# A change to a kernel

A Trainium2 kernel in raw Bass. Each change is traced through the code before it is run; then its result is given, and at the end why.

## The inputs

The reference program's inputs, by name, type and shape:

~~~text
L0_attn_a_x: float32 [2, 2048, 128]
L0_attn_a_Wq: float32 [128, 128]
L0_attn_a_bq: float32 [128]
L0_attn_a_Wk: float32 [128, 128]
L0_attn_a_bk: float32 [128]
L0_attn_a_Wv: float32 [128, 128]
L0_attn_a_bv: float32 [128]
L0_attn_a_Wo: float32 [128, 128]
L0_attn_a_bo: float32 [128]
L0_attn_b_W_up: float32 [128, 128]
L0_attn_b_W_v: float32 [128, 128]
L0_attn_b_W_proj: float32 [128, 128]
L0_attn_b_identity: float32 [128]
L0_attn_b_W_scan_raw: float32 [128, 128]
L0_ffn_Wg: float32 [128, 16]
L0_ffn_w1: float32 [16, 128, 512]
L0_ffn_w2: float32 [16, 512, 128]
~~~

## The kernel

This version passes the check below. Parts that the changes do not touch are left out, as marked.

~~~python
import concourse.bass as bass
from concourse import mybir
from contextlib import ExitStack
fp32 = mybir.dt.float32
bf16 = mybir.dt.bfloat16
i32 = mybir.dt.int32
ALU = mybir.AluOpType
ACT = mybir.ActivationFunctionType
AX = mybir.AxisListType
P = 128
B, T, D = 2, 2048, 128
N = B * T
H = 16
HD = D // H
NT = N // P
EPS = 1e-5
MASKED = -1e30
LEAST = -3e38
SPREAD = (3.4445, -4.7750, 2.0315)
SETTLE = (15 / 8, -10 / 8, 3 / 8)
E_ = 16
F = 512
CAP = (N + E_ - 1) // E_
ROW = D + 4
IDENTITY, GATE, MEAN, RSTD = range(D, ROW)
QUARTERS = 4
JQ = NT // QUARTERS
KEPT = E_ // 2
# ... lines 29 to 34 stand in the diff
    def then(self, instruction):
        self.n += 1
        instruction.then_inc(self.semaphore, 1)
        self.engine.wait_ge(self.semaphore, self.base + self.n)
def stage_semaphores(nc, cx, prefix):
    taken = []
    cx.callback(nc.all_engine_barrier)
    cx.callback(nc.clear_and_free_semaphores, taken)
    def take(name):
        taken.append(nc.alloc_semaphore(name=prefix + name))
        return taken[-1]
    return take
def finish_stats(nc, steps, st, tmp, mean, var):
    mean_a, m2_a, mean_b, m2_b = st[:, :, 1], st[:, :, 2], st[:, :, 4], st[:, :, 5]
    s, d, m2, dd = (tmp[:, k, :] for k in range(4))
    nc.vector.tensor_tensor(s, mean_a, mean_b, ALU.add)
    nc.vector.tensor_tensor(m2, m2_a, m2_b, ALU.add)
    steps.then(nc.vector.tensor_tensor(d, mean_a, mean_b, ALU.subtract))
    steps.then(nc.vector.tensor_tensor(dd, d, d, ALU.mult))
    nc.vector.tensor_scalar(mean, s, 0.5, None, ALU.mult)
    steps.then(nc.vector.tensor_scalar(m2, m2, 1.0 / D, EPS, ALU.mult, ALU.add))
    return nc.vector.scalar_tensor_tensor(out=var, in0=dd, scalar=0.25, in1=m2, op0=ALU.mult, op1=ALU.add)
def project(nc, c, x, Wq, bq, Wk, bk, Wv, bv, Wo, bo, Wscan, Wg, q_parts, k_parts):
    CH = 512
    NCH = N // CH
    TC = CH // P
    NB = NT // B
    with ExitStack() as cx:
        def sb(name, shape, dt=fp32):
            return cx.enter_context(nc.sbuf_tensor(name, shape, dt))
        def ps(name, shape=(P, CH)):
            return cx.enter_context(nc.psum_tensor(name, list(shape), fp32))
        sem = stage_semaphores(nc, cx, "project_")
        W_nat = sb("W_nat", [P, 4, D])
        W_T = sb("W_T", [P, 3, D])
        bias_cols = sb("bias_cols", [P, 2])
        bv_rows = sb("bv_rows", [P, D])
        st = sb("st", [P, NT, 6])
        tmp = sb("tmp", [P, 4, NT])
        mean, var, std, rstd = (sb(n, [P, NT]) for n in ("mean", "var", "std", "rstd"))
        centred = [sb(f"centred{u}", [P, TC, D]) for u in range(2)]
        xn = [sb(f"xn{u}", [P, TC, D]) for u in range(2)]
        xnT = [sb(f"xnT{u}", [P, CH]) for u in range(2)]
        full = [sb(f"full{u}", [P, 2, CH]) for u in range(2)]
        rest = [sb(f"rest{u}", [P, 2, CH]) for u in range(2)]
        parts = [sb(f"parts{k}", [P, 2, 3, CH], bf16) for k in range(4)]
        squares = sb("squares", [P, D])
        norm = sb("norm", [P, 3])
        ones = sb("ones_f", [P, P])
        Wg_nat = sb("Wg_nat", [P, E_])
        bo_col = sb("bo_col", [P, 1])
        bo_wide = sb("bo_wide", [P, P])
        bo_gate = sb("bo_gate", [P, E_])
        psT, psG = ps("psT"), ps("psG")
        psQK = [[ps(f"psQK{u}{a}") for a in range(2)] for u in range(2)]
        psV = [ps(f"psV{u}") for u in range(2)]
        x_loaded = [sem(f"x_loaded{b}") for b in range(B)]
# ... lines 92 to 105 left out
        def _(sp):
# ... lines 107 to 116 left out
            sp.dma_start(bv_rows[:], bv.rearrange("(a d) -> a d", a=1).broadcast_to([P, D])).then_inc(b_loaded, 16)
            sp.dma_start(c.bo_rows[:], bo.rearrange("(a d) -> a d", a=1).broadcast_to([P, D])).then_inc(b_loaded, 16)
# ... lines 119 to 128 left out
        def _(pool):
            for t, value in ((c.ident, 0.0), (c.ident_b, 0.0), (c.causal, 0.0), (c.select, 0.0),
# ... lines 131 to 133 left out
            for m in (c.ident, c.ident_b):
# ... lines 135 to 154 left out
            def normalise(ch, u):
# ... lines 156 to 158 left out
                nc.gpsimd.tensor_tensor(centred[u][:], c.X[sl], mean[sl].unsqueeze(2).broadcast_to([P, TC, D]),
                                        ALU.subtract).then_inc(centred_done, 1)
                pool.wait_ge(centred_done, ch + 1)
                nc.gpsimd.tensor_tensor(xn[u][:], centred[u][:], rstd[sl].unsqueeze(2).broadcast_to([P, TC, D]),
# ... lines 163 to 174 left out
        def _(dve):
            dve.sem_inc(v_done, 2)
# ... lines 177 to 197 left out
            with dve.Fori(0, NCH // 4) as it:
                for k in range(4):
# ... lines 200 to 212 left out
                    nc.vector.tensor_tensor(c.V[:, :, bass.ds(ch, 1), :, :].rearrange("p h c i d -> p (c i) h d"),
                                            psV[u][:].rearrange("p (i h d) -> p i h d", i=TC, h=H),
                                            bv_rows[:].rearrange("p (h d) -> p h d", h=H).unsqueeze(1)
                                            .broadcast_to([P, TC, H, HD]), ALU.add).then_inc(v_done, 1)
# ... lines 217 to 221 left out
            nc.vector.tensor_tensor(c.X_gate[:], psG[:].rearrange("p (t e) -> p t e", e=E_),
                                    std[:].unsqueeze(2).broadcast_to([P, NT, E_]), ALU.mult).then_inc(gate_made, 1)
# ... lines 224 to 229 left out
            nc.vector.tensor_tensor(c.X_gate[:], c.X_gate[:], bo_gate[:].unsqueeze(1).broadcast_to([P, NT, E_]), ALU.add)\
# ... lines 231 to 234 left out
        def _(act):
            act.sem_inc(xT_copied, 2)
            act.sem_inc(full_done, 4)
            act.sem_inc(rest_done, 4)
# ... lines 239 to 263 left out
        def _(pe):
            pe.sem_inc(xT_in_psum, 2)
            pe.sem_inc(v_in_psum, 2)
            pe.sem_inc(lo_pool, 2)
            for k in range(4):
                pe.sem_inc(stored[k], 32)
# ... lines 270 to 309 left out
def constants(nc, cx, c):
# ... lines 311 to 313 left out
    c.ident_b = sb("ident_b", [P, P], bf16)
    c.X = sb("X", [P, NT, D])
# ... lines 316 to 320 left out
    c.X_gate = sb("X_gate", [P, NT, E_])
    c.front = sb("front", [P, NT * D])
    c.A_out = c.front[:].rearrange("p (i s d) -> p i s d", i=NT // B, s=B * H)
    c.v2 = c.front[:].rearrange("p (c j d) -> p c j d", c=SC, j=CW)
    c.weight = sb("weight", [P, NT, E_])
    c.token = sb("token", [P, NT])
    c.trash = sb("trash", [P, NT])
# ... lines 328 to 340 left out
def attend(nc, c, q_parts, k_parts, max_dram, dispatched, w1):
    NH = B * H
    NQ = T // P
    G = 4
    QW = T // G
    SCALE = HD ** -0.5
    R = 3
# ... lines 348 to 351 left out
    GP = G // 2
# ... lines 353 to 355 left out
    for g in range(G):
        kts, diagonal_kts = list(range(4 * g)), list(range(4 * g, 4 * g + 4))
        tiles = [(i, ck) for ck in range(g) for i in range(4 * g, 4 * g + 4)]
        diagonal_tiles = [(i, g) for i in range(4 * g + 3, 4 * g - 1, -1)]
        for count in DIAGONALS[g]:
            for own, below, order in ((kts, diagonal_kts, STEPS), (tiles, diagonal_tiles, MAXES)):
                batch = [own.pop(0) for _ in range(4 - count)] + [below.pop(0) for _ in range(count)]
                order += [(g, kt) for kt in batch] if order is STEPS else batch
    NS = len(STEPS)
    NBATCH = NS // 4
    MIDDLE = 2
    GROUP_END = {g: sum(4 * f + 4 for f in range(g + 1)) // 4 - 1 for g in range(G)}
# ... lines 368 to 376 left out
    with ExitStack() as cx:
# ... lines 378 to 381 left out
        sem = stage_semaphores(nc, cx, "attend_")
# ... lines 383 to 396 left out
        ps_max = [ps(f"ps_max{u}") for u in range(R)]
# ... lines 398 to 436 left out
        def _(sp):
# ... lines 438 to 454 left out
            def blank_slots(s):
                sp.dma_start(dispatched[bass.ds(s * BLANK, BLANK), :].rearrange("(p j) w -> p j w", p=P),
                             c.blank[:].unsqueeze(1).broadcast_to([P, BLANK // P, ROW])).then_inc(blanked, 16)
# ... lines 458 to 485 left out
        def _(pool):
# ... lines 487 to 498 left out
            def prepare_expert_layers():
# ... lines 500 to 502 left out
                nc.gpsimd.iota(c.weight[:], pattern=[[0, NT], [-1, E_]], base=E_, channel_multiplier=0,
                               allow_small_or_imprecise_dtypes=True).then_inc(moe_made, 1)
                for t, base in ((c.token, 0), (c.trash, 2 * N)):
                    nc.gpsimd.iota(t[:], pattern=[[P, NT]], base=base, channel_multiplier=1,
# ... lines 507 to 511 left out
            def add_output_bias(first):
                tiles = slice(first, first + BIAS_TILES)
                nc.gpsimd.tensor_tensor(c.X[:, tiles, :], c.X[:, tiles, :],
                                        c.bo_rows[:].unsqueeze(1).broadcast_to([P, BIAS_TILES, D]), ALU.add)
# ... lines 516 to 522 left out
            def normalise(s, p):
                pool.wait_ge(inv_done, s)
                nc.gpsimd.tensor_tensor(c.A_out[:, :, bass.ds(s - 1, 1), :].rearrange("p i s d -> p i (s d)"),
                                        raw[p][:, :, 0:HD], inv[p][:].unsqueeze(2).broadcast_to([P, NQ, HD]), ALU.mult)\
                  .then_inc(normalised, 1)
            def section(s, j, r, p, exp, nxt):
# ... lines 529 to 538 left out
                if 0 < s <= NT // BIAS_TILES:
# ... lines 540 to 546 left out
        def _(dve):
            dve.sem_inc(max_reduced, AHEAD)
# ... lines 549 to 555 left out
            def section(s, j, r, p, exp, nxt):
                first = s <= 0
                r1 = (r + 1) % R
                for k, (i, ck) in enumerate(MAXES if nxt else []):
                    dve.wait_ge(max_scored, (s + 1) * NS + (k + 1))
                    scores, out = ps_max[(k + r1) % R], chunk_max[r1][:, i, ck:ck + 1]
# ... lines 562 to 577 left out
        def _(act):
            act.preload_act_table_set("natural_log_exp_and_others")
            act.sem_inc(normalised, 2)
# ... lines 581 to 624 left out
        def _(pe):
# ... lines 626 to 634 left out
            def score_for_max(s, j, r, p, k):
# ... lines 636 to 639 left out
                last = nc.tensor.matmul(ps_max[(k + r) % R][:, 0:w], Q[r][rows, i * P:(i + 1) * P],
# ... lines 641 to 643 left out
            def mask_scores(r, p, k, half):
# ... lines 645 to 647 left out
                last = nc.tensor.matmul(ps_s[(k + r) % R][:, q0:q0 + HALF], c.causal[rows, 0, half, :], c.ident_b[rows, rows],
# ... lines 649 to 651 left out
            def mask_for_max(r, p, k, half):
                k0 = MAXES[k][0] % 4 * P + half * HALF
                rows = rows_of(p, HALF)
                last = nc.tensor.matmul(ps_max[(k + r) % R][:, k0:k0 + HALF], c.causal[rows, 1, half, :],
                                        c.ident_b[rows, rows], start=False, stop=half == 1)
# ... lines 657 to 681 left out
                    if nxt:
                        mask_for_max(r1, 1 - p, k, half)
            def products(s, r, n):
                g = STEPS[4 * n][0]
                odd = g % 2 == 1
                first, last_batch = (any(STEPS[4 * n + q][1] == kt for q in range(4)) for kt in (0, 4 * g + 3))
                if first and not odd:
                    wait(pe, o_copied, s * GP + g // 2)
                if n == 0:
                    pe.wait_ge(v_staged, s + 1)
                pe.wait_ge(exp_done, s * NS + 4 * (n + 1))
                cols = slice(0, 32) if odd else slice(VW, VW + 32)
                for q in range(4):
                    kt = STEPS[4 * n + q][1]
                    q0 = max(0, kt - 4 * g) * P if n else 0
                    src = probs[:, n % 3 * 4 + q, q0:] if n else probs0[:, q, :]
                    last = nc.tensor.matmul(ps_o[32 * q:32 * q + 32, q0:], Vp[r][:, kt, cols], src,
                                            start=first and not odd, stop=last_batch and odd)
                last.then_inc(pv_done, 1)
            def combine(s, gp, tiles, misc):
                pe.wait_ge(o_copied, s * GP + (gp + 1))
                wait(pe, misc_read, misc)
                for t in tiles:
                    last = nc.tensor.matmul(comb5[:, gp, :, t, :], O_sb[gp][:, t * P:(t + 1) * P],
                                            c.select[:].rearrange("p (o w) -> p o w", o=2), start=True, stop=True)
                if t == 3:
                    last.then_inc(combined, 1)
            def turn_rows(s, r, f, misc):
                pe.wait_ge(neg_max_split, s * 4 + 2 * (f + 1))
                wait(pe, misc_read, misc)
                nc.tensor.transpose(rows_ps, neg_max_b[r][:, f].rearrange("p a i -> p (a i)"), c.ident_b[:])\
                  .then_inc(rows_in_psum, 1)
            def between(s, j, r, k, exp, nxt):
                first = s == 0
                j1, r1 = following(j, r)
                def misc(name):
                    return reads(s, name, nxt)
                if not exp:
                    if k == TURN_FIRST:
                        turn_rows(0, 0, 0, 0)
                    return
                if k == TURN_SECOND:
                    turn_rows(s, r, 1, misc("rows1"))
                    if not first:
                        products(s - 1, (r - 1) % R, NBATCH - 1)
                elif k % 4 == MIDDLE:
                    products(s, r, k // 4 - 1)
                if k in COMBINE_LAST and not first:
                    combine(s - 1, GP - 1, range(0, 2) if k == COMBINE_LAST[0] else range(2, 4), misc("comb"))
                if k == TURN_FIRST and nxt:
                    turn_rows(s + 1, r1, 0, misc("rows0"))
                if k in COMBINE_FIRST:
                    combine(s, 0, range(0, 2) if k == COMBINE_FIRST[0] else range(2, 4), misc("end"))
            def section(s, j, r, p, exp, nxt):
                for k in range(NS):
                    scores(s, j, r, p, k, exp, nxt)
# ... lines 738 to 744 stand in the diff
    NCH = J // TC
# ... lines 746 to 752 stand in the diff
            return cx.enter_context(nc.sbuf_tensor(f"{name}_{n}", shape, dt))
        def ps(n, shape):
            return cx.enter_context(nc.psum_tensor(f"{name}_{n}", shape, fp32))
        sem = stage_semaphores(nc, cx, f"{name}_")
        st = sb("st", [P, J, 6])
        tmp = sb("tmp", [P, 4, J])
        var, log_var = (sb(n, [P, J]) for n in ("var", "log_var"))
        aT = [sb(f"aT{u}", [P, TC * P]) for u in range(2)]
        rows = sb("rows", [P, J, ROW])
        x = rows[:, :, 0:D]
        rstd = rows[:, :, RSTD]
        best = sb("best", [P, J])
        work = sb("work", [P, J, E_])
        expd = sb("expd", [P, J, E_])
        rank = sb("rank", [P, J])
        onehot = sb("onehot", [P, J + 1, E_])
        totals = [sb(f"totals{q}", [P, E_, JQ]) for q in range(QUARTERS)]
        earlier = [sb(f"earlier{q}", [P, E_, JQ]) for q in range(QUARTERS)]
        place = sb("place", [P, J, E_])
        small = sb("small", [P, 4, J])
        slot_i = sb("slot_i", [P, J], i32)
        w1_sb = sb("w1", [P, E_ - KEPT, F])
        w2_sb = sb("w2", [P, E_, FT, D])
        d_sb = sb("d", [P, J, ROW])
        to_row = [sb(f"to_row{u}", [P, S2], i32) for u in range(2)]
        dT = [t[:, 0:CAP] for t in aT]
        xs = [sb(f"xs{k}", [P, S2, D]) for k in range(3)]
        y = [sb(f"y{u}", [P, S2, D]) for u in range(2)]
        hT = [c.front[:, u * FT * CAP:(u + 1) * FT * CAP].rearrange("p (f s) -> p f s", f=FT) for u in range(2)]
        A_pol, Y_pol, Z_pol = aT[0][:, CAP:CAP + D], aT[0][:, CAP + D:], aT[1][:, CAP:CAP + D]
        polar_ident = {step: sb(f"polar_ident{k}", [P, D]) for k, step in enumerate(dict.fromkeys(polar_steps))}
        psD = [ps(f"psD{u}", [P, 512]) for u in range(2)]
        psH = [ps(f"psH{u}", [P, 1024]) for u in range(2)]
        psY = [ps(f"psY{u}", [P, 512]) for u in range(2)]
        psT = [t[:, 0:TC * P] for t in psH]
        logits = [psH[q % 2][:, 512:512 + JQ * E_].rearrange("p (j e) -> p j e", e=E_) for q in range(QUARTERS)]
        counts = psD[1][:].rearrange("p (j e) -> p j e", e=E_)
        polar_ps = [psD[u][:, CAP:] for u in range(2)]
        made, filled = sem("made"), sem("filled")
        a_in_psum, aT_copied, a_out_in_psum, x_ready = (
            sem(n) for n in ("a_in_psum", "aT_copied", "a_out_in_psum", "x_ready"))
        stats, steps_done = sem("stats"), sem("steps")
        var_ready, var_log, rstd_ready = (sem(n) for n in ("var_ready", "var_log", "rstd_ready"))
        xs_ready, logits_in_psum = sem("xs_ready"), sem("logits_in_psum")
        chosen, scaled, exp_done, counts_in_psum, counted = (sem(n) for n in ("chosen", "scaled", "exp_done", "counts_in_psum", "counted"))
        slots_ready, scattered = sem("slots_ready"), sem("scattered")
        w_loaded = sem("w_loaded")
        d_loaded = [sem(f"d_loaded{k}") for k in range(E_ // 2 + 1)]
        d_in_psum, d_copied, h_in_psum, h_act, h_dve, y_in_psum, y_done, ids_done = (
            sem(n) for n in ("d_in_psum", "d_copied", "h_in_psum", "h_act", "h_dve", "y_in_psum", "y_done", "ids_done"))
        y_sent = [sem(f"y_sent{u}") for u in range(2)]
        polar_made, A_in_psum, A_copied, AA_in_psum, Z_done, Y_done, S_in_psum, S_copied = (
            sem(n) for n in ("polar_made", "A_in_psum", "A_copied", "AA_in_psum", "Z_done", "Y_done", "S_in_psum",
                             "S_copied"))
        block = cx.enter_context(nc.Block())
        def wait(engine, semaphore, value):
            if value > 0:
                engine.wait_ge(semaphore, value)
        def quarter(q):
            return slice(q * JQ, (q + 1) * JQ)
        def chunks_of(q):
            return range(q * CQ, (q + 1) * CQ)
        def load_of(e):
            return e if e < 2 else e // 2 + 1
        @block.sync
        def _(sp):
            for e in range(0, E_, 2):
                sp.dma_start(w2_sb[:, e:e + 2, :, :].rearrange("p e f m -> p (e f) m"),
                             w2[e:e + 2, :, :].rearrange("e (f p) m -> p (e f) m", p=P)).then_inc(w_loaded, 16)
            for e in range(KEPT, E_, 2):
                sp.dma_start(w1_sb[:, e - KEPT:e - KEPT + 2, :], w1[e:e + 2, :, :].rearrange("e m f -> m e f"))\
                  .then_inc(w_loaded, 16)
            for q in range(QUARTERS):
                sp.wait_ge(x_ready, (q + 1) * CQ)
                sp.dma_start(routed.rearrange("(j p) d -> p j d", p=P)[:, quarter(q), :], x[:, quarter(q), :])\
                  .then_inc(filled, 16)
            sp.wait_ge(scattered, 16 * J)
            for e in (0, 1, *range(2, E_, 2)):
                more = 1 if e < 2 else 2
                sp.dma_start(d_sb[:, e * S2:(e + more) * S2, :],
                             dispatched[first_row + e * CAP:first_row + (e + more) * CAP, :]
                             .rearrange("(s p) w -> p s w", p=P)).then_inc(d_loaded[load_of(e)], 16)
            if follow is not None:
                for u in range(2):
                    sp.wait_ge(y_sent[u], E_ // 2 * S2 * 16)
                follow(sp)
        @block.gpsimd
        def _(pool):
            nc.gpsimd.memset(onehot[:, 0, :], 0.0).then_inc(made, 1)
            nc.gpsimd.tensor_copy(rows[:, :, IDENTITY], c.token[:]).then_inc(made, 1)
            for step in polar_ident:
                nc.gpsimd.tensor_scalar(polar_ident[step][:], c.ident[:], step[0], None, ALU.mult).then_inc(polar_made, 1)
            pool.wait_ge(made, 2)
            for q in range(QUARTERS):
                pool.wait_ge(x_ready, (q + 1) * CQ)
                pool.wait_ge(rstd_ready, q + 1)
                pool.wait_ge(slots_ready, 2 * (q + 1))
                for j in range(q * JQ, (q + 1) * JQ):
                    pool.indirect_dma_start(dispatched, bass.IndirectOffsetOnAxis(ap=slot_i[:, j:j + 1], axis=0),
                                            rows[:, j, :], None).then_inc(scattered, 16)
            pool.wait_ge(filled, 16 * QUARTERS)
            for e in range(E_):
                pool.wait_ge(ids_done, e + 1)
                for s in range(S2):
                    pool.wait_ge(y_done, e * S2 + s + 1)
                    row_of = bass.IndirectOffsetOnAxis(ap=to_row[e % 2][:, s:s + 1], axis=0)
                    sent = pool.indirect_dma_start(routed, row_of, y[e % 2][:, s, :], None, bounds_check=N - 1,
                                                   oob_is_err=False)
                    sent.then_inc(y_sent[e % 2], 16)
            for u in range(2):
                pool.wait_ge(y_sent[u], E_ // 2 * S2 * 16)
        @block.vector
        def _(dve):
            steps = Steps(dve, steps_done)
            def choose(q):
                tiles = quarter(q)
                per_token = [P, JQ, E_]
                dve.wait_ge(logits_in_psum, (q + 1) * CQ)
                if q:
                    dve.wait_ge(exp_done, q)
                steps.then(nc.vector.tensor_tensor(expd[:, tiles], logits[q], c.X_gate[:, tiles], ALU.add))
                steps.then(nc.vector.tensor_reduce(best[:, tiles], expd[:, tiles], axis=AX.X, op=ALU.max))
                best_b = best[:, tiles].unsqueeze(2).broadcast_to(per_token)
                steps.then(nc.vector.tensor_tensor(work[:, tiles], expd[:, tiles], best_b, ALU.is_equal))
                nc.vector.tensor_tensor(expd[:, tiles], expd[:, tiles], best_b, ALU.subtract)
                steps.then(nc.vector.tensor_tensor(work[:, tiles], work[:, tiles], c.weight[:, tiles], ALU.mult))
                steps.then(nc.vector.tensor_reduce(rank[:, tiles], work[:, tiles], axis=AX.X, op=ALU.max))
                nc.vector.tensor_tensor(onehot[:, 1 + q * JQ:1 + (q + 1) * JQ, :], c.weight[:, tiles],
                                        rank[:, tiles].unsqueeze(2).broadcast_to(per_token), ALU.is_equal)\
                  .then_inc(chosen, 1)
            def statistics(q):
                tiles = quarter(q)
                for ch in chunks_of(q):
                    part = slice(ch * TC, (ch + 1) * TC)
                    dve.wait_ge(a_out_in_psum, ch + 1)
                    nc.vector.tensor_tensor(x[:, part, :], psY[ch % 2][:].rearrange("p (i d) -> p i d", d=D),
                                            c.X[:, part, :], ALU.add).then_inc(x_ready, 1)
                    dve.wait_ge(x_ready, ch + 1)
                    for j in range(ch * TC, (ch + 1) * TC):
                        nc.vector.bn_stats(st[:, j:j + 1, :], x[:, j:j + 1, :]).then_inc(stats, 1)
                dve.wait_ge(stats, (q + 1) * JQ)
                finish_stats(nc, steps, st[:, tiles, :], tmp[:, :, tiles], rows[:, tiles, MEAN], var[:, tiles])\
                  .then_inc(var_ready, 1)
            def assign(q):
                tiles = quarter(q)
                mine = onehot[:, 1 + q * JQ:1 + (q + 1) * JQ, :]
                dve.wait_ge(counted, q + 1)
                if q:
                    steps.then(nc.vector.tensor_tensor(totals[q][:, :, 0], totals[q][:, :, 0], earlier[q - 1][:, :, JQ - 1],
                                                       ALU.add))
                steps.then(nc.vector.tensor_tensor_scan(out=earlier[q][:].rearrange("p e j -> p (e j)"),
                                                        data0=c.restart[:].rearrange("p e j -> p (e j)"),
                                                        data1=totals[q][:].rearrange("p e j -> p (e j)"), initial=0.0,
                                                        op0=ALU.mult, op1=ALU.add))
                steps.then(nc.vector.tensor_tensor(place[:, tiles], counts[:, tiles],
                                                   earlier[q][:].rearrange("p e j -> p j e"), ALU.add))
                dve.wait_ge(rstd_ready, q + 1)
                nc.vector.tensor_tensor(expd[:, tiles], expd[:, tiles],
                                        rstd[:, tiles].unsqueeze(2).broadcast_to([P, JQ, E_]), ALU.mult).then_inc(scaled, 1)
# ... lines 912 to 922 left out
                nc.vector.tensor_copy(slot_i[:, tiles], dest).then_inc(slots_ready, 1)
                dve.wait_ge(exp_done, q + 1)
                steps.then(nc.vector.tensor_reduce(total, work[:, tiles], axis=AX.X, op=ALU.add))
                nc.vector.reciprocal(rows[:, tiles, GATE], total).then_inc(slots_ready, 1)
# ... lines 927 to 937 left out
            def polar(i):
                if i >= len(polar_steps):
                    return
                _, b, a2 = polar_steps[i]
                dve.wait_ge(polar_made, len(polar_ident))
                dve.wait_ge(A_copied, i + 1)
                nc.vector.scalar_tensor_tensor(out=Z_pol, in0=A_pol, scalar=b, in1=polar_ident[polar_steps[i]][:],
# ... lines 945 to 949 left out
            for i in range(early):
# ... lines 951 to 953 left out
            for e in range(E_):
# ... lines 955 to 958 left out
                if e == 0:
                    polar(early)
# ... lines 961 to 965 left out
                polar(early + e + 1)
                dve.wait_ge(y_in_psum, e + 1)
                for s in range(S2):
                    own, gate = d_sb[:, e * S2 + s, 0:D], d_sb[:, e * S2 + s, GATE:GATE + 1]
                    gated = nc.vector.scalar_tensor_tensor(out=y[u][:, s, :], in0=psY[u][:, s * D:(s + 1) * D],
# ... lines 971 to 973 left out
        def _(act):
# ... lines 975 to 1013 left out
            for i in range(early):
# ... lines 1015 to 1018 left out
            for e in range(E_):
                i = early + e
# ... lines 1021 to 1028 left out
                                     ACT.Relu)\
                  .then_inc(h_act, 1)
                if i in beside_experts:
                    copy_pair(i)
        @block.tensor
        def _(pe):
            def turn_source(q):
                for ch in chunks_of(q):
                    if ch >= 2:
                        pe.wait_ge(aT_copied, ch - 1)
                    for i in range(TC):
                        last = nc.tensor.transpose(psT[ch % 2][:, i * P:(i + 1) * P], source(ch * TC + i), c.ident[:])
                    last.then_inc(a_in_psum, 1)
            def gate(q):
                if q >= 2:
                    pe.wait_ge(chosen, q - 1)
                for ch in chunks_of(q):
                    pe.wait_ge(aT_copied, ch + 1)
                    first = ch % CQ * TC
                    for i in range(TC):
                        last = nc.tensor.matmul(logits[q][:, first + i, :], aT[ch % 2][:, i * P:(i + 1) * P], c.W_gate[:],
                                                start=True, stop=True)
                    last.then_inc(logits_in_psum, 1)
            def project(q):
                for ch in chunks_of(q):
                    if ch >= 2:
                        pe.wait_ge(x_ready, ch - 1)
                    for i in range(TC):
                        last = nc.tensor.matmul(psY[ch % 2][:, i * D:(i + 1) * D], aT[ch % 2][:, i * P:(i + 1) * P],
                                                c.W_out[:], start=True, stop=True)
                    last.then_inc(a_out_in_psum, 1)
            def count(q):
                mine = slice(q * JQ * E_, (q + 1) * JQ * E_)
                pe.wait_ge(chosen, q + 1)
                nc.tensor.matmul(psD[0][:, mine], c.ones[:], onehot[:, q * JQ:(q + 1) * JQ, :]
                                 .rearrange("p j e -> p (j e)"), start=True, stop=True).then_inc(counts_in_psum, 1)
                nc.tensor.matmul(psD[1][:, mine], c.up_to[:], onehot[:, 1 + q * JQ:1 + (q + 1) * JQ, :]
                                 .rearrange("p j e -> p (j e)"), start=True, stop=True).then_inc(counts_in_psum, 1)
            pe.wait_ge(made, 1)
            turn_source(0)
            for q in range(QUARTERS):
                gate(q)
                project(q)
                if q + 1 < QUARTERS:
                    turn_source(q + 1)
                count(q)
            pe.wait_ge(slots_ready, 2 * QUARTERS)
            def square(i):
                wait(pe, S_copied, i)
                nc.tensor.matmul(polar_ps[i % 2][:, 0:D], c.S[:, 0, :], c.S[:, 0, :], start=True, stop=True)\
                  .then_inc(A_in_psum, 1)
            def square_again(i):
                pe.wait_ge(A_copied, i + 1)
                nc.tensor.matmul(polar_ps[i % 2][:, 0:D], A_pol, A_pol, start=True, stop=True).then_inc(AA_in_psum, 1)
            def next_pair(i):
                pe.wait_ge(Y_done, i + 1)
                nc.tensor.matmul(polar_ps[i % 2][:, 0:D], c.S[:, 1, :], Y_pol, start=True, stop=True)
# ... lines 1086 to 1093 stand in the diff
                pe.wait_ge(xs_ready, e + 1)
                if e >= 2:
                    pe.wait_ge(d_copied, e - 1)
                    if early + e - 2 in beside_experts:
                        pe.wait_ge(S_copied, early + e - 1)
                for s in range(S2):
                    last = nc.tensor.transpose(psD[e % 2][:, s * P:(s + 1) * P], xs[e % 3][:, s, :], c.ident[:])
                last.then_inc(d_in_psum, 1)
            def up(e):
                pe.wait_ge(d_copied, e + 1)
                if e >= 2:
                    pe.wait_ge(h_act, e - 1)
                    pe.wait_ge(h_dve, e - 1)
                i = early + e
                if i in beside_experts:
                    square(i)
                own = c.w1[:, e, :] if e < KEPT else w1_sb[:, e - KEPT, :]
                for f in range(FT):
                    if f == FT // 2 and i in beside_experts:
                        square_again(i)
                    last = nc.tensor.matmul(psH[e % 2][:, f * CAP:(f + 1) * CAP], own[:, f * P:(f + 1) * P],
                                            dT[e % 2], start=True, stop=True)
                    if f % 2:
                        last.then_inc(h_in_psum, 1)
                if i in beside_experts:
                    next_pair(i)
            def down(e):
                pe.wait_ge(h_act, e + 1)
                pe.wait_ge(h_dve, e + 1)
                if e >= 2:
                    pe.wait_ge(y_done, (e - 1) * S2)
                for s in range(S2):
                    for f in range(FT):
                        last = nc.tensor.matmul(psY[e % 2][:, s * D:(s + 1) * D], hT[e % 2][:, f, s * P:(s + 1) * P],
                                                w2_sb[:, e, f, :], start=f == 0, stop=f == FT - 1)
                last.then_inc(y_in_psum, 1)
            pe.wait_ge(w_loaded, 16 * (E_ + E_ - KEPT) // 2)
            turn(0)
            turn(1)
            up(0)
            for e in range(E_):
                if e + 2 < E_:
                    turn(e + 2)
                if e + 1 < E_:
                    up(e + 1)
                down(e)
LANES = 4
W_LANE = D // LANES
SHIFTS = [1 << k for k in range(T.bit_length() - 1)]
RMS_EPS = 1e-8
SHIFT_MOVES = 4
def scan_tensors(nc, cx, c):
    def sb(name, shape, dt=fp32):
        return cx.enter_context(nc.sbuf_tensor(name, shape, dt))
    c.q = sb("q", [P, SC, CW, D])
    c.L = [sb(f"L{ch}", [P, CW, D]) for ch in range(SC)]
# ... lines 1150 to 1154 left out
    sem = stage_semaphores(nc, cx, "scan_items_")
# ... lines 1156 to 1160 left out
def shift_in(sp, c, ch, shift):
    left, own = c.L[ch], c.q[:, ch]
    first = ch % (SC // B) == 0
    before = None if first else c.q[:, ch - 1]
# ... lines 1165 to 1170 left out
    else:
        n = shift // P
        moves = []
        for rows in (slice(0, P // 2), slice(P // 2, P)):
            source = c.ident_rows[rows].unsqueeze(1).broadcast_to([P // 2, n, D])
# ... lines 1176 to 1181 left out
    for to, source in moves:
        sp.dma_start(to, source).then_inc(c.l_loaded[ch], 16)
def lane_product(nc, c, ch, l):
    return nc.gpsimd.tensor_tensor(
        c.lane_products[ch % 2][:, l].rearrange("p (j m) d -> p j m d", m=LANES),
        c.L[ch][:, :, l * W_LANE:(l + 1) * W_LANE].unsqueeze(2).broadcast_to([P, CW, LANES, W_LANE]),
# ... lines 1188 to 1191 left out
def scan_inputs(nc, c, W_up, W_v, W_proj, identity):
    with ExitStack() as cx:
# ... lines 1194 to 1197 left out
        sem = stage_semaphores(nc, cx, "scan_inputs_")
        W_nat = sb("Wb_nat", [P, 3, D])
        W_T = sb("Wb_T", [P, 2, D])
        st = sb("st_b", [P, NT, 6])
        tmp = sb("tmp_b", [P, 4, NT])
        mean, var, log_var, rstd, std, shift = (
            sb(n, [P, NT]) for n in ("mean_b", "var_b", "log_var_b", "rstd_b", "std_b", "shift_b"))
        psT, psQ, psV = ps("psT_b"), ps("psQ_b"), ps("psV_b")
        psG = cx.enter_context(nc.psum_tensor("psG_b", [P, NT * E_], fp32))
# ... lines 1207 to 1217 left out
        def _(sp):
            for m, w in enumerate((W_up, W_v, W_proj)):
                sp.dma_start(W_nat[:, m, :], w).then_inc(w_loaded, 16)
            sp.dma_start(c.ident_rows[:], identity.rearrange("(a d) -> a d", a=1).broadcast_to([P, D]))\
# ... lines 1222 to 1227 left out
        def _(pool):
# ... lines 1229 to 1234 left out
        def _(dve):
# ... lines 1236 to 1269 left out
            nc.vector.tensor_tensor(c.X_gate[:], psG[:].rearrange("p (t e) -> p t e", e=E_),
                                    std[:].unsqueeze(2).broadcast_to([P, NT, E_]), ALU.mult).then_inc(gate_made, 1)
# ... lines 1272 to 1274 left out
        def _(act):
# ... lines 1276 to 1314 left out
        def _(pe):
# ... lines 1316 to 1345 left out
def scan(nc, c):
    LA, LW, CE = LANES, W_LANE, CW * D
    NS = len(SHIFTS)
    G = NS * SC
# ... lines 1350 to 1353 left out
    with ExitStack() as cx:
# ... lines 1355 to 1358 left out
        sem = stage_semaphores(nc, cx, "scan_")
# ... lines 1360 to 1371 left out
        psU, psS = ps("psU", CE // 2), ps("psS", CE // 2)
        scores = psS[:, P:2 * P].rearrange("p (r m) -> p r m", m=LA)
        part_done, x_new, gated = sem("part_done"), sem("x_new"), sem("gated")
# ... lines 1375 to 1382 left out
        def chunks(engine, section):
# ... lines 1384 to 1388 left out
            for k in range(LAG):
                section(G + k, NS, k, False)
# ... lines 1391 to 1393 left out
        def reached(g, lag):
            return not isinstance(g, int) or 0 <= g - lag < G
        @block.sync
        def _(sp):
            for s in range(NS - 1):
                for ch in range(SC):
                    sp.wait_ge(x_new, s * SC + ch + 1)
                    shift_in(sp, c, ch, SHIFTS[s + 1])
        @block.gpsimd
        def _(pool):
# ... lines 1404 to 1411 left out
            for ch in range(SC):
                pool.wait_ge(x_new, G - SC + ch + 1)
# ... lines 1414 to 1416 left out
        def _(dve):
            def section(g, s, ch, head):
# ... lines 1419 to 1423 left out
                if reached(g, 3):
                    dve.wait_ge(rs_done, g - 2)
                    nc.vector.tensor_tensor(psZ[:].rearrange("p (r d) -> p r d", d=LW),
                                            psZ[:].rearrange("p (r d) -> p r d", d=LW),
                                            rs[:].rearrange("p j l -> p (j l)").unsqueeze(2)
                                            .broadcast_to([P, ROWS, LW]), ALU.mult).then_inc(z_done, 1)
                    dve.wait_ge(z_done, g - 2)
                    nc.vector.tensor_tensor(c.q[:, (ch - 3) % SC].rearrange("p j d -> p (j d)"), psZ[:],
                                            c.L[(ch - 3) % SC][:].rearrange("p j d -> p (j d)"), ALU.add)\
                      .then_inc(x_new, 1)
                if reached(g, 1):
# ... lines 1435 to 1437 left out
                    nc.vector.tensor_tensor(shifted[:], scores, best[:].unsqueeze(2).broadcast_to([P, LA * CW, LA]),
# ... lines 1439 to 1444 left out
                    for half in range(2):
                        rows = slice(half * ROWS // 2, (half + 1) * ROWS // 2)
                        dve.wait_ge(v_in_psum, (g - 1) * 2 + (half + 1))
                        nc.vector.tensor_tensor(weighted[v][:, rows],
                                                expd[:, :, rows].rearrange("p l r -> p r l").unsqueeze(3)
                                                .broadcast_to([P, ROWS // 2, LA, LW]),
                                                psV[:, half * CE // 2:(half + 1) * CE // 2]
                                                .rearrange("p (r d) -> p r d", d=LW).unsqueeze(2)
                                                .broadcast_to([P, ROWS // 2, LA, LW]), ALU.mult).then_inc(weighed, 1)
# ... lines 1454 to 1460 left out
            dve.wait_ge(x_new, G)
        @block.scalar
        def _(act):
            def section(g, s, ch, head):
# ... lines 1465 to 1469 left out
                def copy_u(half):
                    cols = slice(half * CE // 2, (half + 1) * CE // 2)
                    act.wait_ge(u_in_psum, g * 2 + (half + 1))
                    nc.scalar.activation(c.UT[u][:, cols], psU[:], ACT.Copy).then_inc(uT_copied, 1)
# ... lines 1474 to 1509 left out
        def _(pe):
            def section(g, s, ch, head):
                u, v = ch % 2, 1 - ch % 2
                def sum_scores():
                    pe.wait_ge(p_done, g)
                    products = lane_products[v][:].rearrange("p l r d -> p (l r) d")
                    for d in range(PART, LW):
                        nc.tensor.matmul(psS[:, 0:P], products[:, :, d], c.ident[:], start=d == PART, stop=False,
                                         is_transpose=True)
                    pe.wait_ge(part_done, g)
                    nc.tensor.matmul(psS[:, 0:P], part_scores[:], c.ident[:], start=False, stop=True, is_transpose=True)\
                      .then_inc(sT_in_psum, 1)
                def turn_scores():
                    pe.wait_ge(sT_copied, g)
                    wait(pe, shifted_done, g - 1)
                    nc.tensor.transpose(psS[:, P:2 * P], scores_T[:], c.ident[:]).then_inc(s_in_psum, 1)
                def sum_z(tiles):
                    for j in tiles:
                        for m in range(LA):
                            last = nc.tensor.matmul(psZT[:, j * P:(j + 1) * P], weighted[u][:, j * LA + m, :, :].rearrange("p l d -> p (l d)"), c.ident[:],
                                                    start=m == 0, stop=m == LA - 1, is_transpose=True)
                    if tiles[-1] in (HC - 1, CW - 1):
                        last.then_inc(zT_in_psum, 1)
                def turn_z(half):
                    pe.wait_ge(zT_copied, (g - 2) * 2 + (half + 1))
                    for j in range(half * HC, (half + 1) * HC):
                        last = nc.tensor.transpose(psZ[:, j * D:(j + 1) * D], zT[:, j * P:(j + 1) * P], c.ident[:])
                    last.then_inc(z_in_psum, 1)
                def sum_u(half):
                    wait(pe, uT_copied, g * 2 + half)
                    for j in range(half * HC, (half + 1) * HC):
                        for k, t in enumerate((c.L[ch][:, j, :], c.q[:, ch, j, :])):
                            last = nc.tensor.matmul(psU[:, j % HC * P:(j % HC + 1) * P], t, c.ident[:], start=k == 0,
                                                    stop=k == 1, is_transpose=True)
                    last.then_inc(u_in_psum, 1)
                if reached(g, 1):
                    sum_scores()
                if reached(g, 2):
                    pe.wait_ge(weighed, g * 2 - 2)
                    wait(pe, zT_copied, (g - 2) * 2)
                    sum_z(range(0, HC // 2))
                if reached(g, 1):
                    turn_scores()
                if reached(g, 2):
                    sum_z(range(HC // 2, HC))
                    sum_z(range(HC, CW))
                if head:
                    pe.wait_ge(c.l_loaded[ch], s * (16 * SHIFT_MOVES) + 16 * SHIFT_MOVES)
                    sum_u(0)
                if reached(g, 2):
                    wait(pe, x_new, g - 2)
                    turn_z(0)
                    turn_z(1)
                if head:
                    sum_u(1)
                if head:
                    for half in range(2):
                        wait(pe, weighed, g * 2 + (half - 1))
                        pe.wait_ge(uT_copied, g * 2 + (half + 1))
                        for j in range(half * HC, (half + 1) * HC):
                            last = nc.tensor.matmul(psV[:, j * D:(j + 1) * D], c.UT[u][:, j * P:(j + 1) * P],
# ... lines 1571 to 1576 stand in the diff
    max_dram = nc.dram_tensor("max_rows_dram", [2, NT // B, P], bf16).ap()
    dispatched = nc.dram_tensor("dispatched", [3 * N, ROW], fp32).ap()
    routed = nc.dram_tensor("routed", [N, D], fp32).ap()
    class Shared:
        pass
    c = Shared()
    with ExitStack() as cx:
        constants(nc, cx, c)
        with ExitStack() as cx_attention:
            attention_tensors(nc, cx_attention, c)
            project(nc, c, x, Wq, bq, Wk, bk, Wv, bv, Wo, bo, W_scan_raw, Wg, q_parts, k_parts)
            attend(nc, c, q_parts, k_parts, max_dram, dispatched, w1)
        def heads_of(t):
            b, i = divmod(t, NT // B)
            return c.A_out[:, i, b * H:(b + 1) * H, :].rearrange("p h d -> p (h d)")
        with ExitStack() as cx_scan:
            scan_semaphores(nc, cx_scan, c)
            moe(nc, c, "m0", heads_of, w1, w2, dispatched, 0, routed, POLAR, lambda sp: load_tokens(sp, c, routed))
            scan_tensors(nc, cx_scan, c)
            scan_inputs(nc, c, W_up, W_v, W_proj, identity)
            scan(nc, c)
        moe(nc, c, "m1", lambda t: c.v2[:, t // CW, t % CW, :], w1, w2, dispatched, N, out, [])
_INS = ["L0_attn_a_x", "L0_attn_a_Wq", "L0_attn_a_bq", "L0_attn_a_Wk", "L0_attn_a_bk", "L0_attn_a_Wv", "L0_attn_a_bv",
        "L0_attn_a_Wo", "L0_attn_a_bo", "L0_attn_b_W_up", "L0_attn_b_W_v", "L0_attn_b_W_proj", "L0_attn_b_identity",
        "L0_attn_b_W_scan_raw", "L0_ffn_Wg", "L0_ffn_w1", "L0_ffn_w2"]
def kernel(**inputs):
    import numpy as _np
    import concourse.bacc as _bacc
    from concourse import mybir as _mybir
    from concourse.bass_utils import run_bass_kernel_spmd as _run
    nc = _bacc.Bacc("TRN2", target_bir_lowering=False, num_devices=1)
    arrays, args = {}, []
    for name in _INS:
        a = _np.ascontiguousarray(inputs[name])
        if name == "L0_attn_a_x":
            a = a.reshape(N, D)
        arrays[f"in_{name}_dram"] = a
        args.append(nc.dram_tensor(f"in_{name}_dram", a.shape, _mybir.dt.from_np(a.dtype), kind="ExternalInput").ap())
    out = nc.dram_tensor("out_0_dram", (N, D), fp32, kind="ExternalOutput").ap()
    hybrid_layer(nc, *args, out)
    r = _run(nc, [arrays], core_ids=[0])
    return r.results[0]["out_0_dram"].reshape(B, T, D)
~~~

## The check

Each version is built for the chip and then run in the instruction-level simulator with its race detector on. The run must end, and the outputs must be finite and agree with the reference within bounds. A version can fail by a data race, a semaphore race, a deadlock, NaN or inf, wrong values, a read of memory that it has not written, or a refusal by the build. The simulator fills memory that was never written with NaN and refuses most reads of bytes that still belong to an earlier tile.

## Change 1, to the kernel above

~~~diff
--- before.py
+++ after.py
@@ -29,6 +29,10 @@
 SC = 4
 CW = N // SC // P
 POLAR = [SPREAD] * 13 + [SETTLE] * 3
+def keep_busy(nc, c, bank, count):
+    for _ in range(count):
+        nc.tensor.matmul(bank[:, 0:512], c.ident_b[:], c.ident_b[:].unsqueeze(1).broadcast_to([P, 4, P]),
+                         start=True, stop=True)
 class Steps:
     def __init__(self, engine, semaphore, base=0):
         self.engine, self.semaphore, self.base, self.n = engine, semaphore, base, 0
@@ -738,7 +742,9 @@
                     between(s, j, r, k, exp, nxt)
             sections(section)
             products(NH - 1, (NH - 1) % R, NBATCH - 1)
+            keep_busy(nc, c, ps_max[0], 3)
             combine(NH - 1, GP - 1, range(4), reads(NH - 1, "end", False))
+            keep_busy(nc, c, ps_max[0], 5)
 def moe(nc, c, name, source, w1, w2, dispatched, first_row, routed, polar_steps, follow=None):
     J = NT
     TC = 4
@@ -746,7 +752,7 @@
     CQ = NCH // QUARTERS
     S2 = CAP // P
     FT = F // P
-    early = 6 if polar_steps else 0
+    early = 4 if polar_steps else 0
     beside_experts = range(early, len(polar_steps))
     with ExitStack() as cx:
         def sb(n, shape, dt=fp32):
@@ -1086,8 +1092,17 @@
                 nc.tensor.matmul(polar_ps[i % 2][:, D:], Y_pol, c.S[:, 1, :], start=True, stop=True).then_inc(S_in_psum, 1)
             for i in range(early):
                 square(i)
+                keep_busy(nc, c, psY[1], 1)
                 square_again(i)
+                keep_busy(nc, c, psY[1], 1)
                 next_pair(i)
+                keep_busy(nc, c, psY[1], 1)
+            if not early:
+                for tiles in range(NT - 6, NT, 2):
+                    pe.wait_ge(scattered, 16 * tiles)
+                    keep_busy(nc, c, psY[1], 6)
+                pe.wait_ge(scattered, 16 * NT)
+                keep_busy(nc, c, psY[1], 8)
             def turn(e):
                 if e < 2:
                     wait(pe, S_copied, early)
@@ -1571,6 +1586,10 @@
                                                     c.S[:, 0, :], start=True, stop=True)
                         last.then_inc(v_in_psum, 1)
             chunks(pe, section)
+            pe.wait_ge(x_new, G - 1)
+            keep_busy(nc, c, psU, 18)
+            pe.wait_ge(x_new, G)
+            keep_busy(nc, c, psU, 6)
 def hybrid_layer(nc, x, Wq, bq, Wk, bk, Wv, bv, Wo, bo, W_up, W_v, W_proj, identity, W_scan_raw, Wg, w1, w2, out):
     q_parts = nc.dram_tensor("q_parts", [3, P, N], bf16).ap()
     k_parts = nc.dram_tensor("k_parts", [3, P, N], bf16).ap()
~~~

### Trace

1. Hunks in order.
 - `keep_busy` is new: `count` bf16 matmuls, stationary `c.ident_b`, moving `[P, 4, P]` broadcast, output `bank[:, 0:512]`, `start=True, stop=True`, no semaphore.
 - `attend`, PE tail: 3 and then 5 of them on `ps_max[0]`, around the last `combine`.
 - `moe`: `early` goes from 6 to 4, so `beside_experts` becomes `range(4, 16)`.
 - `moe`, PE: one filler on `psY[1]` after each of `square`, `square_again`, `next_pair`. With `early == 0`, waits on `scattered` at partial counts, with 6 fillers each, then at the full count with 8.
 - `scan`, PE tail: waits `x_new >= G - 1` and `>= G`, with 18 and 6 fillers on `psU`.

2. Operands of `keep_busy`. `c.ident_b` is `[P, P]` bf16 and is made in `constants` on the outer stack, so it lives through all stages. Pool writes it during `project`, and barriers close the stages. The output is 512 fp32 = 2048 bytes, exactly one bank, which is the Trainium skill's PSUM limit for one matmul. Moving elements are 4 x 128 = 512. A zero step in a later free dimension is an ordinary element step. The output is a 2-D pattern against a 3-D moving pattern with equal counts. No printed line shows the builder refusing that, so nothing is concluded from it.

3. Is `ps_max[0]` still being read by VectorE when `attend` ends? The maxima of section s+1 are scored and reduced in section s, only `if nxt`. In the last section `turn_rows(s, r, 1, ...)` waits `neg_max_split >= s * 4 + 4`. That value follows from the completed chunk maxima, and therefore from every read of `ps_max`. The lines making the split are left out, but the dependency through the data is required by the passing kernel. `products` before the fillers writes `ps_o`, and `combine` writes `comb5`. The three `ps_max`, three `ps_s`, the output bank and the miscellaneous bank are separate uses; their allocation is partly left out. Nothing afterwards reads `ps_max`. No fault is visible.

4. `early = 4`: does buffer parity survive? `polar_ps[i % 2]` is columns 256..511 of `psD[i % 2]`, while `turn(e)` writes columns 0..255 of `psD[e % 2]`. With i = 4 + e the parities agree, as with 6. The last pair is i = 15, e = 11, below `E_ = 16`.
 - First trip: `turn(0)` waits `S_copied >= 4`; `up(0)` runs `square(4)`, which waits 4, then `square_again(4)`, which waits `A_copied >= 5`.
 - Middle, e = 5: `turn(7)` has i - 2 index 4 + 5 = 9 in range and waits `S_copied >= 10`. `up(6)` runs `square(10)`, also waiting 10, supplied by ACT's `copy_pair(9)` in expert 5. That needs `next_pair(9)` from `up(5)`, already issued.
 - Last: `turn(13)` tests 15, in range, and waits `S_copied >= 16`, the total of 16 pairs. `turn(14)` tests 16, out of range, and does not wait.

5. Can `polar` on VectorE form a cycle with this? In expert e it runs `polar(4 + e + 1)` before waiting `y_in_psum >= e + 1`. PE issues `up(e + 1)` before `down(e)`, so the square it needs precedes the output it later waits for. At e = 11, `polar(16)` returns at once, and `up(12)` has i = 16 outside the range. No cycle.

6. Fillers on `psY[1]`, a 512-column bank. Its last earlier readers are the VectorE additions in `statistics`, chunks 1, 3, 5, 7. VectorE waits `x_ready >= ch + 1` after each, up to 8. PE has passed `pe.wait_ge(slots_ready, 2 * QUARTERS)` = 8, and the last of those increments comes from `assign(3)`, which waits `rstd_ready >= 4`, itself downstream of `statistics(3)`. All reads have finished. The next writer is `down(1)`, on PE again, with `start=f == 0`, and the skill states that MATMULs start and complete in program order. `psY[1]` is a different bank from `psD`, so the polar results keep their data. This closes.

7. The branch `if not early` runs in `m1` only, where `polar_steps` is `[]`. `range(NT - 6, NT, 2)` with NT = 32 gives tiles 26, 28, 30: waits at 416, 448, 480, then 512. Who increments `scattered`? Pool: `pool.indirect_dma_start(dispatched, ...).then_inc(scattered, 16)`, once per j. Before quarter 3, Pool waits for `x_ready`, `rstd_ready` and `slots_ready`, none of which says that a scatter has landed. It then issues j = 24..31 back to back. So up to 8 transfers from this quarter, and possibly earlier ones, are in flight on one semaphore when PE waits for 416.

8. Which increments meet 416? The intended set is j = 0..25. But each DMA is up to 16 engine-side +1 writes, and the Trainium skill's DMA page says two DMAs in flight on one semaphore can let a wait pass before the earlier has landed, because the later one's early increments fill the count. Running it: j = 0..24 complete gives 400; 8 increments from j = 25 and 8 from j = 26 make 416. Another order reaches 416 with j = 25 alone. 448 and 480 can be met the same way. Only 512 = 16 x 32 needs every increment.

9. Does some line order the scatters one by one, closing this? Pool's loop has no wait between two `indirect_dma_start` calls, and sharing a queue does not order completions by the skill. The old consumer, SP, waits `scattered` at `16 * J`, the whole total. `d_loaded` has one semaphore per load, and `y_sent` is split by buffer. Those waits do not take a prefix of an unordered stream. The new waits do. The fillers read only `c.ident_b`, so no data depends on the early passage. Values stay right, but the wait itself is ambiguous, which is what a semaphore-race check looks for.

10. Would these waits hang? All 32 scatters are issued by Pool independently of PE's progress here, because `slots_ready` is already 8. The total 512 arrives. No deadlock.

11. `scan` tail. `psU` has CE // 2 = 512 columns. ACT's last `copy_u` reads are covered by `pe.wait_ge(uT_copied, g * 2 + (half + 1))`, which at g = 43 reaches 88. `x_new` is incremented by VectorE in order, 44 times, so 43 and 44 are met by one sequence only. VectorE's work for those does not wait on the fillers. It closes.

12. Weighing. PSUM reuse, polar parity and the scan waits hold. The one place no line closes is `pe.wait_ge(scattered, 16 * tiles)` at 416, 448 and 480 while several scatters share the semaphore; it is present whatever the values. The uncertainty is whether the detector treats the Pool queue's transfers as ordered in completion. The forecast is a semaphore race in `m1`.

Verdict before the run: it fails with a semaphore race (chance of passing: 30 in 100).

### Result

The version failed with a semaphore race.

~~~text
SemaphoreRace: PE (I-22854) waits for semaphore $119 m1_scattered >= 416, which can be met by Pool (I-21900) (incremented it to 16), Pool (I-21903) (incremented it to 32), Pool (I-21906) (incremented it to 48), Pool (I-21909) (incremented it to 64), Pool (I-21912) (incremented it to 80), Pool (I-21915) (incremented it to 96), Pool (I-21918) (incremented it to 112), Pool (I-21921) (incremented it to 128), Pool (I-21927) (incremented it to 144), Pool (I-21930) (incremented it to 160), Pool (I-21933) (incremented it to 176), Pool (I-21936) (incremented it to 192), Pool (I-21939) (incremented it to 208), Pool (I-21942) (incremented it to 224), Pool (I-21945) (incremented it to 240), Pool (I-21948) (incremented it to 256), Pool (I-21954) (incremented it to 272), Pool (I-21957) (incremented it to 288), Pool (I-21960) (incremented it to 304), Pool (I-21963) (incremented it to 320), Pool (I-2196
~~~

## Trying a fix

Step 8 found it: `m1_scattered >= 416` is PE's wait for `tiles` = 26. Pool's entries, 16 up to 320 before the cut, are unordered scatters, as step 9 says. Separate semaphores make every wait a full total without serialising scatters; 448 and 480 need them too.

~~~diff
--- before.py
+++ after.py
@@ -802,5 +802,7 @@
         xs_ready, logits_in_psum = sem("xs_ready"), sem("logits_in_psum")
         chosen, scaled, exp_done, counts_in_psum, counted = (sem(n) for n in ("chosen", "scaled", "exp_done", "counts_in_psum", "counted"))
-        slots_ready, scattered = sem("slots_ready"), sem("scattered")
+        slots_ready = sem("slots_ready")
+        scatters = [J - 6, 2, 2, 2]
+        scattered = [sem(f"scattered{k}") for k in range(len(scatters))]
         w_loaded = sem("w_loaded")
         d_loaded = [sem(f"d_loaded{k}") for k in range(E_ // 2 + 1)]
@@ -833,5 +835,6 @@
                 sp.dma_start(routed.rearrange("(j p) d -> p j d", p=P)[:, quarter(q), :], x[:, quarter(q), :])\
                   .then_inc(filled, 16)
-            sp.wait_ge(scattered, 16 * J)
+            for landed, n in zip(scattered, scatters):
+                sp.wait_ge(landed, 16 * n)
             for e in (0, 1, *range(2, E_, 2)):
                 more = 1 if e < 2 else 2
@@ -856,5 +859,5 @@
                 for j in range(q * JQ, (q + 1) * JQ):
                     pool.indirect_dma_start(dispatched, bass.IndirectOffsetOnAxis(ap=slot_i[:, j:j + 1], axis=0),
-                                            rows[:, j, :], None).then_inc(scattered, 16)
+                                            rows[:, j, :], None).then_inc(scattered[max(0, (j - (J - 8)) // 2)], 16)
             pool.wait_ge(filled, 16 * QUARTERS)
             for e in range(E_):
@@ -1099,9 +1102,7 @@
                 keep_busy(nc, c, psY[1], 1)
             if not early:
-                for tiles in range(NT - 6, NT, 2):
-                    pe.wait_ge(scattered, 16 * tiles)
-                    keep_busy(nc, c, psY[1], 6)
-                pe.wait_ge(scattered, 16 * NT)
-                keep_busy(nc, c, psY[1], 8)
+                for k, n in enumerate(scatters):
+                    pe.wait_ge(scattered[k], 16 * n)
+                    keep_busy(nc, c, psY[1], 6 if k < 3 else 8)
             def turn(e):
                 if e < 2:
~~~

Scatters 0 to 25 raise the first semaphore to 416, and each later pair raises its own to 32, so every PE wait needs all increments of its semaphore. SP waits for all four totals before reading `dispatched`. Three more semaphores are taken per `moe` call. The main risks are a left-out line that uses `scattered` and a second fault hidden by this stop; neither looks likely from the printed code. Chance of passing: 88 in 100.

The patched version passed the check.

The pass confirms that the separate semaphores remove the ambiguity for the simulator; the patched version was not run on a chip. The patch cures the fault: 26 scatters make 416 and each later pair makes 32, with no order added between scatters. It gives up three semaphores per `moe` call and no part of the change. The forecast's risk of a left-out use of `scattered` did not arise, and the printed code shows no other place to mend.

## Why change 1 failed

A wait on a DMA semaphore for a count below the total is safe only when every increment it does not count is ordered after the wait, or after all the increments it counts. The DMA page of the Trainium skill gives the ground: each transfer's engines finish independently. Before the change SP's `sp.wait_ge(scattered, 16 * J)` needed all 512, so no increment was left over.

On a chip an early passage would only start fillers sooner, into idle `psY[1]`, since they read only `c.ident_b`. By the code, only the checker objects; not run on a chip.

The trace in hindsight. The forecast was right; steps 7 to 9 decided it, and they hold. Recounted and correct: `turn(7)` waits for 10, `turn(13)` for 16, `uT_copied` reaches 88, `x_new` reaches 44. Step 3 rested on left-out lines for the split of the maxima and the bank allocation; step 2 left the builder's view of the filler operands open. The result settles step 12's doubt whether the checker treats Pool's transfers as ordered in completion: it does not. The patched version keeps the fillers on `ps_max[0]`, `psY[1]` and `psU`, and `early = 4`, so those doubts are settled for the simulator.

To carry over. When a change adds a wait on a DMA semaphore below its full total, check whether a transfer beyond the ones it counts can be issued before those have all landed; if so the wait is ambiguous, even when it serves only for timing and no data depends on it.
